# A change to a kernel

A Trainium2 kernel in raw Bass. Each change is traced through the code before it is run; then its result is given, and at the end why.

## The inputs

From the reference program:

~~~python
kernel_name = 'mk_gnn_resnorm_d4_gnn_r64_34cb14'
~~~

The reference program's inputs, by name, type and shape:

~~~text
x: float32 [100000, 128]
src: int32 [50000]
dst: int32 [50000]
edge_attr_64: float32 [50000, 64]
edge_type_64: int32 [50000]
edge_weight1: float32 [50000, 1]
L0_gnn_global_state: float32 [64]
L0_gnn_Wm1: float32 [128, 256]
L0_gnn_bm1: float32 [128]
L0_gnn_Wm2: float32 [128, 128]
L0_gnn_bm2: float32 [128]
L0_gnn_Wu1: float32 [128, 320]
L0_gnn_bu1: float32 [128]
L0_gnn_Wu2: float32 [128, 128]
L0_gnn_bu2: float32 [128]
L0_gnn_ln_g: float32 [128]
L0_gnn_ln_b: float32 [128]
L1_gnn_W: float32 [128, 128]
L1_gnn_att_src: float32 [4, 32]
L1_gnn_att_dst: float32 [4, 32]
L1_gnn_bias: float32 [128]
L2_gnn_v_b: float32 [4, 128, 128]
L2_gnn_a_rb: float32 [64, 4]
L2_gnn_loop_weight: float32 [128, 128]
L3_gnn_W1: float32 [2, 128, 128]
L3_gnn_root1: float32 [128, 128]
L3_gnn_b1: float32 [128]
L3_gnn_W2: float32 [2, 128, 128]
L3_gnn_root2: float32 [128, 128]
L3_gnn_b2: float32 [128]
~~~

## The kernel

This version passes the check below. Parts that the changes do not touch are left out, as marked.

~~~python
from contextlib import ExitStack
import concourse.bass as bass
from concourse import mybir
F32 = mybir.dt.float32
BF16 = mybir.dt.bfloat16
I32 = mybir.dt.int32
ALU = mybir.AluOpType
ACT = mybir.ActivationFunctionType
AX = mybir.AxisListType
P = 128
C = 128
N = 100000
TILES = 392
RING = 7
ET = 2 * RING
ESTEPS = TILES // ET
ED = 64
RELS = 64
BASES = 4
HEADS = 4
HD = C // HEADS
RB = 8
BLOCK = P * RB
BLOCKS = -(-N // BLOCK)
W = 136
HEAD = N
ROWS = -(-(N + P) // BLOCK) * BLOCK
AWAY = float(1 << 22)
PAD_DST = 1 << 21
LOW = 1.0e30
LN_EPS = 1e-5
FIELDS = 4
SORT_COLS = 14
def up_to(eng, sem, count, per=1):
    if isinstance(count, int) and count <= 0:
        return
    eng.wait_ge(sem, count * per)
def edge_steps(eng, body):
    body(0)
    with eng.Fori(1, ESTEPS - 1) as i:
        body(i)
# ... lines 42 to 52 stand in the diff
    with eng.Fori(start, stop) as i:
        for u in range(slots):
            turn(i * slots + u, u, i)
    for k in range(stop * slots, BLOCKS + furthest):
        turn(k, k % slots, k // slots)
def block_rows(block):
    return min(block * BLOCK, N - BLOCK) if isinstance(block, int) else block * BLOCK
def rows_of(table, block, width):
    return table[bass.ds(block_rows(block), BLOCK), :].rearrange("(p j) f -> p (j f)", p=P)
class Chain:
    def __init__(self, eng, sem, per):
        self.eng, self.sem, self.per, self.k, self.item = eng, sem, per, 0, 0
    def start(self, item):
        self.item, self.k = item, 0
    def __call__(self, instruction):
        self.k += 1
        assert self.k <= self.per
        instruction.then_inc(self.sem, 1)
        self.eng.wait_ge(self.sem, self.item * self.per + self.k)
def build(nc, D, out, upto=99):
    with ExitStack() as ctx:
        _build(nc, D, out, ctx, upto)
def _build(nc, D, out, ctx, upto):
    def sb(name, shape, dt=F32, c=ctx):
        return c.enter_context(nc.sbuf_tensor(name, shape, dt))
    def sem(name):
        return ctx.enter_context(nc.semaphore(name))
    class Phase:
        def __init__(self, name):
            self.name, self.sems = name, []
        def __call__(self, what):
            self.sems.append(nc.alloc_semaphore(name=f"{self.name}_{what}"))
            return self.sems[-1]
# ... lines 86 to 97 left out
    K = {}
    for name in ("ident", "ones"):
        K[name] = sb(name, [P, P])
    wload = []
    def weight(name, rows, cols):
        K[name] = sb("w_" + name, [rows, cols])
        wload.append((K[name][:, :], D[name]))
    weight("wm1x", C, C); weight("wm1e", ED, C); weight("wm1g", 64, C)
    weight("wm2", C, C); weight("wu1x", C, C); weight("wu1a", C, C); weight("wu1g", 64, C)
    weight("wu2", C, C); weight("gstate", 64, 1); weight("bm1", C, 1); weight("bu1", C, 1)
    one3 = sb("one3", [3, P], BF16)
    bm2_parts = sb("bm2_parts", [3, C + 1], BF16)
    bu2_parts = sb("bu2_parts", [3, 4 * C], BF16)
    weight("vb", C, BASES * C); weight("loop", C, C)
    weight("sw1", C, 2 * C); weight("root1", C, C); weight("sw2", C, 2 * C); weight("root2", C, C)
    K["wgat"] = sb("w_gat", [C, C + HEADS])
    K["wdst"] = sb("w_dst", [C, HEADS])
    K["wself"] = sb("w_self", [C, HEADS])
    K["atts"] = sb("w_atts", [C, C]); K["attd"] = sb("w_attd", [C, C])
    K["arb"] = sb("w_arb", [P, BASES * RELS])
    for name in ("bm2", "bu2", "ln_g", "ln_b", "gbias", "sb1", "sb2"):
        K[name] = sb("r_" + name, [P, C])
    src = sb("src", [P, TILES], I32)
    dsti = sb("dsti", [P, TILES], I32)
    dst_gather = sb("dst_gather", [P, TILES], I32)
    target = sb("target", [P, TILES], I32)
    keep = sb("keep", [P, TILES])
    reset = sb("reset", [P, TILES])
    etype = sb("etype", [P, TILES])
    eweight = sb("eweight", [P, TILES])
    eweight1 = sb("eweight1", [P, TILES])
    coef = sb("coef", [P, TILES, BASES])
# ... lines 130 to 136 stand in the diff
    seam = {n: sb("seam_" + n, [P, P]) for n in ("tt", "th", "ht", "hh")}
    src_now = [sb(f"src_now{h}", [P, RING], I32) for h in range(2)]
    dst_now = [sb(f"dst_now{h}", [P, RING], I32) for h in range(2)]
    target_now = [sb(f"target_now{h}", [P, RING], I32) for h in range(2)]
    xs = [sb(f"xs{q}", [P, C]) for q in range(RING)]
    acc = [sb(f"acc{q}", [P, W]) for q in range(RING)]
    hrow = sb("hrow", [P, W])
    trow = sb("trow", [P, W])
    psum = [ctx.enter_context(nc.psum_tensor(f"bank{i}", [P, 512], F32)) for i in range(8)]
    dstf = sb("dstf", [P, TILES])
    etypei = sb("etypei", [P, TILES], I32)
    shift_up = sb("shift_up", [P, P])
    shift_down = sb("shift_down", [P, P])
    unsorted = sb("unsorted", [1, 1], I32)
    edges_in, made, order_steps, order_pe = sem("edges_in"), sem("made"), sem("order_steps"), sem("order_pe")
    with ExitStack() as c0:
        falls = sb("falls", [P, TILES], c=c0)
        ends = sb("ends", [P, 6], c=c0)
        block = c0.enter_context(nc.Block())
        @block.sync
        def _(sp):
            for o, i in ((src, D["src"]), (dsti, D["dst"]), (etypei, D["etype"]), (eweight, D["eweight"])):
                sp.dma_start(o[:, :], i).then_inc(edges_in, 16)
        @block.gpsimd
        def _(pool):
            mats = ((K["ident"], 0), (shift_up, -1), (shift_down, 1))
            for m, _ in mats:
                pool.memset(m[:, :], 0.0).then_inc(made, 1)
            pool.wait_ge(made, 3)
            for m, base in mats:
                pool.affine_select(out=m[:, :], in_=m[:, :], compare_op=ALU.not_equal, fill=1.0,
                                   base=base, pattern=[[-1, P]], channel_multiplier=1).then_inc(made, 1)
        @block.vector
        def _(dve):
            n = [0]
            def link(ins):
                n[0] += 1
                ins.then_inc(order_steps, 1)
                dve.wait_ge(order_steps, n[0])
# ... lines 176 to 184 left out
            link(dve.tensor_reduce(ends[:, 2:3], falls[:, :], AX.X, ALU.add))
# ... lines 186 to 188 left out
        def _(pe):
# ... lines 190 to 195 left out
    with ExitStack() as c0:
        steps, on, sent_rows, row_in = sorting("steps"), sorting("on"), sorting("sent_rows"), sorting("row_in")
        iotas, counted, ranked, now_ready = sorting("iotas"), sorting("counted"), sorting("ranked"), sorting("now_ready")
        row = sb("sort_row", [P, TILES], c=c0)
# ... lines 200 to 214 left out
        def _(pool):
# ... lines 216 to 242 left out
        def _(dve):
            n = [0]
            def link(ins):
                n[0] += 1
                ins.then_inc(steps, 1)
                dve.wait_ge(steps, n[0])
# ... lines 249 to 252 left out
            with dve.If(n_unsorted > 0):
                dve.wait_ge(iotas, 2)
                link(dve.tensor_scalar(runs_[:, :], runs_[:, :], 0.0, -0.5, ALU.is_lt, ALU.add))
                for g in range(TILES // SORT_COLS):
                    cols = slice(g * SORT_COLS, (g + 1) * SORT_COLS)
# ... lines 258 to 260 left out
                    link(dve.tensor_reduce(rank[:, cols], grid[:, :, :], AX.X, ALU.add))
                before = n[0]
                per = 2 + 3 * (TILES // SORT_COLS)
                with dve.Fori(0, P) as r:
                    k = [0]
                    def link_r(ins):
                        k[0] += 1
                        ins.then_inc(steps, 1)
                        dve.wait_ge(steps, r * per + (before + k[0]))
                    dve.wait_ge(row_in, r * 16 + 16)
                    link_r(dve.tensor_copy(row[:, :], rowi[:, :]))
                    link_r(dve.tensor_scalar(bound[:, :], dstf[:, :], runs_[:, bass.ds(r, 1)], None, ALU.add))
                    for g in range(TILES // SORT_COLS):
                        cols = slice(g * SORT_COLS, (g + 1) * SORT_COLS)
                        link_r(dve.tensor_tensor(grid[:, :, :], all_(row), own(bound, cols), ALU.is_lt))
                        link_r(dve.tensor_reduce(counts[:, :], grid[:, :, :], AX.X, ALU.add))
# ... lines 277 to 292 left out
    with ExitStack() as c0:
        ZB = 7
        zero = sb("zero", [P, RB * W], c=c0)
# ... lines 296 to 300 left out
        row_loads = [(K[n], D[n]) for n in ("bm2", "bu2", "ln_g", "ln_b", "gbias", "sb1", "sb2", "atts", "attd", "arb")]
        n_w = len(wload) + 1 + len(row_loads)
        @block.sync
        def _(sp):
# ... lines 305 to 310 left out
        def _(act):
            act.wait_ge(const_done, 1)
            dst = AGG.rearrange("(b p j) f -> p b (j f)", p=P, j=RB)
            for b in range(0, ROWS // BLOCK, ZB):
                act.dma_start(dst[:, b:b + ZB, :],
                              zero[:, :].unsqueeze(1).to_broadcast([P, ZB, RB * W])).then_inc(zeroed, 16)
            act.wait_ge(zeroed, 16 * (ROWS // BLOCK // ZB))
        @block.gpsimd
        def _(pool):
# ... lines 320 to 324 left out
        def _(dve):
            n = [0]
            def link(ins):
                n[0] += 1
                ins.then_inc(prep, 1)
                dve.wait_ge(prep, n[0])
# ... lines 331 to 333 left out
            link(dve.memset(half[:, :], -0.5))
# ... lines 335 to 375 left out
            for bias, o in ((K["bm2"], [bm2_parts[:, 0:C]]), (K["bu2"], [bu2_parts[:, j * C:(j + 1) * C] for j in range(4)])):
                rest, part, whole = [t[0:3, 0:C] for t in tf[0:3]]
                link(dve.tensor_copy(rest, bias[0:3, :]))
# ... lines 379 to 386 left out
            for name, o in (("atts", K["wgat"][:, C:]), ("attd", K["wdst"][:, :])):
                link(dve.tensor_tensor(K[name][:, :], K["wgat"][:, 0:C], K[name][:, :], ALU.mult))
                link(dve.tensor_reduce(o, K[name][:, :].rearrange("p (h d) -> p h d", h=HEADS), AX.X, ALU.add))
# ... lines 390 to 394 left out
        def _(pe):
# ... lines 396 to 410 left out
    def edges(name, kind, table, s):
# ... lines 412 to 418 left out
        with c:
# ... lines 420 to 428 left out
            if kind == "mlp":
# ... lines 430 to 439 left out
            LAG = 1 if kind == "mlp" else 0
            LAG_SUM = 2 if kind == "mlp" else 0
            if kind == "mlp":
                @block.sync
                def _(sp):
                    def load_from(attributes):
                        def body(i):
                            for h in range(2):
                                up_to(sp, turned, i * ET - ET + (h + 1) * RING if not isinstance(i, int) or i else 0)
# ... lines 449 to 457 left out
            def _(pool):
# ... lines 459 to 473 left out
                def body(i):
                    for h in range(2):
                        last = isinstance(i, int) and i == ESTEPS - 1 and h == 1
# ... lines 477 to 498 left out
            def _(pe):
                def turn(i, u, t):
# ... lines 501 to 503 left out
                    if kind == "mlp":
# ... lines 505 to 523 left out
                def message(u, t):
                    k = u % 2
                    x_t = xt[k]
                    pe.wait_ge(zt_ready if kind == "mlp" else xt_ready, t + 1)
                    up_to(pe, msg_read, t - 1)
                    if kind == "mlp":
# ... lines 530 to 541 left out
                def body(i):
                    for u in range(ET):
# ... lines 544 to 546 left out
                        elif not (isinstance(i, int) and i == ESTEPS - 1):
                            turn(i + 1, 0, t + 1)
                        if kind == "mlp":
                            hidden(u, t)
                        if not (isinstance(t, int) and t < LAG):
# ... lines 552 to 556 left out
            def _(act):
                def relu(u, t):
# ... lines 559 to 561 left out
                    act.activation(zt[k][:, :], psum[2 + k][:, 0:C], ACT.Relu,
                                   bias=bias_m[:, 0:1]).then_inc(zt_ready, 1)
                def body(i):
                    for u in range(ET):
                        t, k = i * ET + u, u % 2
                        act.wait_ge(turned, t + 1)
                        up_to(act, hid_ready if kind == "mlp" else msg_ready, t - 1)
                        n = 2 * C if two else C
                        act.activation(xt[k][:, 0:n], psum[k][:, 0:n], ACT.Copy).then_inc(xt_ready, 1)
                        if kind == "mlp" and not (isinstance(t, int) and t < LAG):
# ... lines 572 to 580 left out
            def _(dve):
                steps = {"mlp": 10, "gat": 9, "bases": 3, "spline1": 2, "spline2": 2}[kind]
                link = Chain(dve, step_sem, steps)
                def column(tensor, t):
                    return tensor[:, bass.ds(t, 1)]
                def coefficients(i, n):
# ... lines 587 to 599 left out
                    else:
                        link(dve.tensor_reduce(coef[:, lo, b], prod[:, :, :], AX.X, ALU.add))
                def body(i):
                    for u in range(ET):
                        t, k = i * ET + u, u % 2
                        if kind == "mlp":
# ... lines 606 to 610 left out
                        elif not (isinstance(t, int) and t < LAG_SUM):
                            add(i, u - LAG_SUM, t - LAG_SUM)
                        if kind == "mlp" and 1 <= u <= 10:
                            coefficients(i, u - 1)
                def add(i, u, t):
# ... lines 616 to 618 left out
                    if kind != "mlp":
# ... lines 620 to 625 left out
                    if kind == "mlp":
# ... lines 627 to 653 left out
                def weigh_bases(i, u, t):
                    msg, o = psum[4 + u % 2], run[u % 2][:, :]
                    dve.wait_ge(msg_ready, t + 1)
                    for b in range(BASES):
                        m, cf = msg[:, b * C:(b + 1) * C], coef[:, bass.ds(t, 1), b]
                        if b == 0:
                            dve.tensor_scalar(o, m, cf, None, ALU.mult).then_inc(step_sem, 1)
                            if not (isinstance(t, int) and t == 0):
# ... lines 662 to 678 left out
        loaded, joined, copied, written, steps2 = s("seam_loaded"), s("seam_joined"), s("seam_copied"), s("seam_written"), s("seam_steps")
        spread_rows, exped = s("seam_rows"), s("seam_exp")
        c = ExitStack()
        with c:
# ... lines 683 to 691 left out
            def _(sp):
# ... lines 693 to 696 left out
            def _(pe):
# ... lines 698 to 710 left out
            def _(dve):
                n = [0]
                def link(ins):
                    n[0] += 1
                    ins.then_inc(steps2, 1)
                    dve.wait_ge(steps2, n[0])
                if two:
# ... lines 718 to 728 left out
                    for a, (m_t, m_h) in enumerate((("tt", "th"), ("ht", "hh"))):
                        for b, m in enumerate((m_t, m_h)):
                            link(dve.tensor_tensor(mx[:, :, :], psum[2 + b][:, :].rearrange("p (h j) -> p h j", h=HEADS),
                                                   mask[m][:, :].unsqueeze(1).to_broadcast([P, HEADS, P]), ALU.add))
                            link(dve.tensor_reduce(sm[:, 2 + b, :], mx[:, :, :], AX.X, ALU.max))
# ... lines 734 to 738 left out
                    for o, i, f in ((tr, tail, ft), (hrow, hrow, fh)):
                        link(dve.tensor_tensor(heads(o[:, 0:C]), heads(i[:, 0:C]), spread(f, HD), ALU.mult))
                        ins = dve.tensor_tensor(o[:, C:C + 4], i[:, C:C + 4], f, ALU.mult)
                        if o is tr:
                            link(ins)
                        else:
                            ins.then_inc(exped, 1)
# ... lines 746 to 748 left out
                    dve.tensor_copy(trow[:, 0:width], psum[0][:, 0:width]).then_inc(copied, 1)
                else:
                    dve.wait_ge(joined, 1)
                    dve.tensor_copy(trow[:, 0:width], psum[0][:, 0:width]).then_inc(copied, 1)
            if two:
                @block.scalar
                def _(act):
                    act.wait_ge(exped, 1)
                    act.activation(sm[:, 8:10, :], sm[:, 6:8, :], ACT.Exp).then_inc(copied, 1)
            @block.gpsimd
            def _(pool):
                pool.wait_ge(copied, 2 if two else 1)
                pool.wait_ge(loaded, 16)
                for row, index in ((trow, t_index), (hrow, h_index)):
                    pool.indirect_dma_start(AGG, bass.IndirectOffsetOnAxis(ap=index[:, 0:1], axis=0), row[:, :], None,
                                            bounds_check=ROWS - 1, oob_is_err=False).then_inc(written, 16)
                pool.wait_ge(written, 32)
    def node_phase(name, kind, x_in, x_res, x_out):
        own = Phase(name)
        nodes(name, kind, x_in, x_res, x_out, own)
        own.end()
    def nodes(name, kind, x_in, x_res, x_out, s):
        mlp, gat, res, norm = kind == "mlp", kind == "gat", kind == "spline2", kind != "spline1"
        SLOTS = 6
        x_got = [s(f"x_got{u}") for u in range(SLOTS)]
        a_got = [s(f"a_got{u}") for u in range(SLOTS)]
        r_got = [s(f"r_got{u}") for u in range(SLOTS)] if res else None
        stored = [s(f"stored{u}") for u in range(SLOTS)]
        turned, xt_ready, o_ready = s("turned"), s("xt_ready"), s("o_ready")
        y_ready, v_ready, r_ready, out_ready = s("y_ready"), s("v_ready"), s("r_ready"), s("out_ready")
        step_sem, pool_steps, a_used = s("steps"), s("pool_steps"), s("a_used")
        if mlp:
# ... lines 781 to 788 stand in the diff
            w_applied = s("w_applied")
            d_ready, e_ready, w_ready, a_weighed = s("d_ready"), s("e_ready"), s("w_ready"), s("a_weighed")
            score_steps, weigh_steps = s("score_steps"), s("weigh_steps")
        c = ExitStack()
        with c:
            def ring(what, width, n=SLOTS):
                return [sb(f"{name}_{what}{u}", [P, width], c=c) for u in range(n)]
            X, A, Y = ring("X", RB * C), ring("A", RB * W), ring("Y", RB * C)
            if gat or res:
                B = ring("B", RB * C)
            if res:
                R = ring("R", RB * C)
            xt = [ring(f"xt{k}_", 512, 2) for k in range(2)]
            if mlp:
                at = [ring(f"at{k}_", 512, 2) for k in range(2)]
                rt = [ring(f"rt{k}_", 512, 2) for k in range(2)]
                L = ring("L", RB * C)
                degree = sb(f"{name}_degree", [P, RB], c=c)
                inverse = ring("inverse", RB, 2)
            if gat:
                g_small = sb(f"{name}_gs", [P, 4, RB * HEADS], c=c)
# ... lines 810 to 821 stand in the diff
            halves = lambda t, h: rows3(t)[:, 4 * h:4 * h + 4, :]
            bank3 = lambda b: psum[b][:, :].rearrange("p (j f) -> p j f", j=4)
            per_row = lambda r: r[:, :].unsqueeze(1).to_broadcast([P, RB, C])
            out_bank = lambda u, h: (6 if mlp or u % 2 == 0 else 2) + h
            OUT = L if mlp else Y
            ACT_ROWS = 5 if mlp else RB
            @block.sync
            def _(sp):
                def load_a(b, u, i):
                    up_to(sp, a_turned if mlp else a_used, b - SLOTS + 1, 2 if mlp else 1)
                    sp.dma_start(A[u][:, :], rows_of(AGG, b, W)).then_inc(a_got[u], 16)
                def load_x(b, u, i):
                    if mlp:
                        up_to(sp, y_ready, b - SLOTS + 1, 2)
                        up_to(sp, xl_ready, b - SLOTS + 1)
                    elif gat:
                        up_to(sp, turned, b - SLOTS + 1, 2)
                        up_to(sp, xb_ready, b - SLOTS + 1)
                    elif kind == "rgcn":
                        up_to(sp, v_ready, b - SLOTS + 1)
                    else:
                        up_to(sp, turned, b - SLOTS + 1, 2)
                    sp.dma_start(X[u][:, :], rows_of(x_in, b, C)).then_inc(x_got[u], 16)
                    if res:
                        up_to(sp, xb_ready, b - SLOTS + 1)
                        sp.dma_start(R[u][:, :], rows_of(x_res, b, C)).then_inc(r_got[u], 16)
                def store(b, u, i):
                    sp.wait_ge(out_ready, b + 1)
                    if mlp:
                        sp.wait_ge(pool_out_ready, b + 1)
                    if isinstance(b, int) and b == BLOCKS - 1:
                        sp.wait_ge(stored[(u - 1) % SLOTS], 16 * ((b - 1) // SLOTS + 1))
                    sp.dma_start(rows_of(x_out, b, C), OUT[u][:, :]).then_inc(stored[u], 16)
                pipeline(sp, SLOTS, *{"mlp": [(0, load_a), (2, load_x), (8, store)],
                                      "gat": [(0, load_a), (0, load_x), (5, store)]}
                         .get(kind, [(0, load_a), (0, load_x), (5, store)]))
                for u in range(SLOTS):
# ... lines 859 to 875 stand in the diff
                    pool.tensor_tensor(rows3(B[u]), rows3((R if res else X)[u]), per_row(K["sb2" if res else "gbias"]), ALU.add)\
                        .then_inc(xb_ready, 1)
                def add_ln_b(b, u, i):
                    pool.wait_ge(x_got[u], (i + 1) * 16)
                    up_to(pool, stored[u], i, 16)
                    pool.tensor_tensor(rows3(L[u]), rows3(X[u]), per_row(K["ln_b"]), ALU.add).then_inc(xl_ready, 1)
                def weigh_edges(b, u, i):
                    pool.wait_ge(w_ready, b + 1)
# ... lines 884 to 889 stand in the diff
                def scale_half(b, u, i):
                    pool.wait_ge(inv_ready, b + 1)
                    v = sums3(A[u])[:, 0:4, 0:C]
# ... lines 893 to 913 stand in the diff
                    pe.wait_ge(x_got[u], (i + 1) * 16)
                    for h in range(2):
                        up_to(pe, xt_ready, (b - 1) * 2 + h + 1)
                        for j in range(4):
                            q = pe.transpose(psum[h][:, j * P:(j + 1) * P], X[u][:, (4 * h + j) * C:(4 * h + j + 1) * C],
                                             K["ident"][:, :])
                        q.then_inc(turned, 1)
                def turn_a(b, u, i):
                    for h in range(2):
                        pe.wait_ge(a_scaled[h], b + 1)
                        up_to(pe, at_ready, (b - 1) * 2 + h + 1)
                        for j in range(4):
                            q = pe.transpose(psum[2 + h][:, j * P:(j + 1) * P],
                                             A[u][:, (4 * h + j) * W:(4 * h + j) * W + C], K["ident"][:, :])
                        q.then_inc(a_turned, 1)
                def hidden(b, u, i):
                    for h in range(2):
                        pe.wait_ge(xt_ready, b * 2 + h + 1)
                        pe.wait_ge(at_ready, b * 2 + h + 1)
                        up_to(pe, rt_ready, (b - 1) * 2 + h + 1)
                        pe.matmul(psum[4 + h][:, :], K["wu1x"][:, :], xt[u % 2][h][:, :], start=True, stop=False)
                        pe.matmul(psum[4 + h][:, :], K["wu1a"][:, :], at[u % 2][h][:, :], start=False, stop=True)\
                            .then_inc(hid_ready, 1)
                def output(b, u, i):
                    w = {"mlp": K["wu2"][:, :], "gat": K["wgat"][:, 0:C], "rgcn": K["loop"][:, :],
                         "spline1": K["root1"][:, :], "spline2": K["root2"][:, :]}[kind]
                    lhs, ready = (rt, rt_ready) if mlp else (xt, xt_ready)
                    for h in range(2):
                        pe.wait_ge(ready, b * 2 + h + 1)
                        up_to(pe, y_ready, (b - (1 if mlp else 2)) * 2 + h + 1)
                        if gat and h == 0:
                            up_to(pe, d_ready, b - 1)
                        bank = out_bank(u, h)
                        if mlp:
                            pe.matmul(psum[bank][:, :], one3[:, :], bu2_parts[:, :], start=True, stop=False)
                        for j in range(4):
                            q = pe.matmul(psum[bank][:, j * C:(j + 1) * C], lhs[u % 2][h][:, j * P:(j + 1) * P], w,
                                          start=not mlp, stop=not mlp or j == 3)
                            if gat:
                                r = 4 * h + j
                                q = pe.matmul(psum[4 + u % 2][:, r * HEADS:(r + 1) * HEADS], lhs[u % 2][h][:, j * P:(j + 1) * P],
                                              K["wself"][:, :], start=True, stop=True)
                        q.then_inc(o_ready, 1)
                if mlp:
                    pipeline(pe, SLOTS, (0, turn_x), (0, turn_a), (1, hidden), (2, output))
                else:
                    pipeline(pe, SLOTS, (0, turn_x), (1, output))
            @block.scalar
            def _(act):
                def copy_x(b, u, i):
                    for h in range(2):
                        act.wait_ge(turned, b * 2 + h + 1)
                        up_to(act, hid_ready if mlp else o_ready, (b - 2) * 2 + h + 1)
                        act.activation(xt[u % 2][h][:, :], psum[h][:, :], ACT.Copy).then_inc(xt_ready, 1)
                def copy_a(b, u, i):
                    for h in range(2):
                        act.wait_ge(a_turned, b * 2 + h + 1)
                        up_to(act, hid_ready, (b - 2) * 2 + h + 1)
                        act.activation(at[u % 2][h][:, :], psum[2 + h][:, :], ACT.Copy).then_inc(at_ready, 1)
                def relu(b, u, i):
                    for h in range(2):
                        act.wait_ge(hid_ready, b * 2 + h + 1)
                        up_to(act, o_ready, (b - 2) * 2 + h + 1)
                        act.activation(rt[u % 2][h][:, :], psum[4 + h][:, :], ACT.Relu, bias=bias_u[:, 0:1])\
                            .then_inc(rt_ready, 1)
                def exp(b, u, i):
                    act.wait_ge(d_ready, b + 1)
                    up_to(act, w_ready, b - 1)
# ... lines 982 to 991 stand in the diff
                    pipeline(act, SLOTS, (0, copy_x), (0, copy_a), (3, normalise(0, Y, n1_ready)), (1, relu),
                             (5, normalise(1, L, out_ready)))
                elif gat:
                    pipeline(act, SLOTS, (0, copy_x), (1, exp), (4, normalise(0, Y, out_ready)))
                elif norm:
                    pipeline(act, SLOTS, (0, copy_x), (3, normalise(0, Y, out_ready)))
                else:
                    pipeline(act, SLOTS, (0, copy_x))
# ... lines 1000 to 1019 stand in the diff
                    dve.tensor_scalar(degree[:, :].unsqueeze(2), sums3(A[u])[:, :, C:C + 1], 1.0, None, ALU.max)\
                        .then_inc(degree_ready, 1)
                    dve.wait_ge(degree_ready, b + 1)
                    up_to(dve, a_scaled[0], b - 1)
                    dve.reciprocal(inv[:, :], degree[:, :]).then_inc(inv_ready, 1)
                    dve.wait_ge(inv_ready, b + 1)
                    dve.tensor_copy(invdeg[:, bass.ds(b, 1), :], inv[:, :].unsqueeze(1))
# ... lines 1027 to 1048 stand in the diff
                    steps = Chain(dve, score_steps, 5)
                    steps.start(b)
                    es, me, mx = g_small[:, 0, :], g_small[:, 1, :], g_small[:, 2, :]
                    diff, sc = g_diff[u % 2], psum[4 + u % 2][:, 0:n_]
                    s_e, m_e = sums3(A[u])[:, :, C:C + 4], sums3(A[u])[:, :, C + 4:C + 8]
                    dve.wait_ge(a_got[u], (i + 1) * 16)
                    steps(dve.tensor_scalar(by_row(me), s_e, 0.0, -LOW, ALU.is_equal, ALU.mult))
                    dve.wait_ge(o_ready, b * 2 + 2)
                    dve.tensor_tensor(by_row(me), by_row(me), m_e, ALU.add)
                    steps(dve.tensor_scalar(es, sc, 0.2, None, ALU.mult))
                    steps(dve.tensor_tensor(es, sc, es, ALU.max))
                    steps(dve.tensor_tensor(mx, me, es, ALU.max))
                    steps(dve.tensor_tensor(diff[:, 0, :], me, mx, ALU.subtract))
                    dve.tensor_tensor(diff[:, 1, :], es, mx, ALU.subtract).then_inc(d_ready, 1)
                def weights(b, u, i):
                    steps = Chain(dve, weigh_steps, 3)
                    steps.start(b)
                    ce, cs = g_exp[u % 2][:, 0, :], g_exp[u % 2][:, 1, :]
                    total, own_w = g_small[:, 3, :], g_own[:, :]
                    dve.wait_ge(e_ready, b + 1)
                    steps(dve.tensor_tensor(by_row(total), sums3(A[u])[:, :, C:C + 4], by_row(ce), ALU.mult))
                    steps(dve.tensor_tensor(total, total, cs, ALU.add))
                    steps(dve.reciprocal(total, total))
                    up_to(dve, a_weighed, b - 1)
                    dve.tensor_tensor(own_w, cs, total, ALU.mult)
                    dve.tensor_tensor(g_edges[u % 2][:, :], ce, total, ALU.mult).then_inc(w_ready, 1)
                    dve.wait_ge(w_ready, b + 1)
                    up_to(dve, stored[u], i, 16)
                    for h in range(2):
                        ins = dve.tensor_tensor(Y[u][:, h * 512:(h + 1) * 512].rearrange("p (q d) -> p q d", d=HD),
                                                psum[out_bank(u, h)][:, :].rearrange("p (q d) -> p q d", d=HD),
                                                own_w[:, h * 16:(h + 1) * 16].unsqueeze(2).to_broadcast([P, 16, HD]), ALU.mult)
                        ins.then_inc(y_ready, 1)
                def add_edges(b, u, i):
                    link.start(b)
                    dve.wait_ge(a_weighed, b + 1)
                    dve.wait_ge(y_ready, b * 2 + 2)
# ... lines 1086 to 1092 stand in the diff
                    dve.wait_ge(a_got[u], (i + 1) * 16)
                    up_to(dve, stored[u], i, 16)
                    if kind == "rgcn":
                        for h in range(2):
                            dve.wait_ge(o_ready, b * 2 + h + 1)
                            ins = dve.tensor_tensor(halves(Y[u], h), bank3(out_bank(u, h)), sums3(A[u])[:, 4 * h:4 * h + 4, 0:C],
                                                    ALU.add)
                            ins.then_inc(y_ready, 1)
                        dve.wait_ge(y_ready, b * 2 + 2)
# ... lines 1102 to 1108 stand in the diff
                        if j % 4 == 0:
                            dve.wait_ge(o_ready, b * 2 + h + 1)
                        ins = dve.scalar_tensor_tensor(
                            Y[u][:, j * C:(j + 1) * C], A[u][:, j * W:j * W + C], invdeg[:, bass.ds(b, 1), j],
                            psum[out_bank(u, h)][:, (j % 4) * C:(j % 4 + 1) * C], ALU.mult, ALU.add)
                        if j % 4 == 3:
                            ins.then_inc(y_ready, 1)
                    dve.wait_ge(y_ready, b * 2 + 2)
                    if kind == "spline1":
                        dve.sem_inc(a_used, 1)
                        dve.tensor_tensor(rows3(Y[u]), rows3(Y[u]), per_row(K["sb1"]), ALU.add).then_inc(out_ready, 1)
                    else:
                        dve.wait_ge(xb_ready, b + 1)
# ... lines 1122 to 1130 stand in the diff
                else:
                    pipeline(dve, SLOTS, (0, add_sums))
    edge_phase("e0", "mlp", D["x"])
    if upto < 1: return
    node_phase("n0", "mlp", D["x"], None, X1)
    if upto < 2: return
    edge_phase("e1", "gat", X1)
    if upto < 3: return
    node_phase("n1", "gat", X1, None, X2)
    if upto < 4: return
    edge_phase("e2", "bases", X2)
    node_phase("n2", "rgcn", X2, None, X3)
    if upto < 5: return
    edge_phase("e3", "spline1", X3)
    node_phase("n3", "spline1", X3, None, HT)
    if upto < 6: return
    edge_phase("e4", "spline2", HT)
    node_phase("n4", "spline2", HT, X3, out)
def _layout(x, src, dst, edge_attr_64, edge_type_64, edge_weight1, L0_gnn_global_state, L0_gnn_Wm1, L0_gnn_bm1,
            L0_gnn_Wm2, L0_gnn_bm2, L0_gnn_Wu1, L0_gnn_bu1, L0_gnn_Wu2, L0_gnn_bu2, L0_gnn_ln_g, L0_gnn_ln_b,
            L1_gnn_W, L1_gnn_att_src, L1_gnn_att_dst, L1_gnn_bias, L2_gnn_v_b, L2_gnn_a_rb, L2_gnn_loop_weight,
            L3_gnn_W1, L3_gnn_root1, L3_gnn_b1, L3_gnn_W2, L3_gnn_root2, L3_gnn_b2):
    import numpy as np
    def runs(a, fill):
        a = np.asarray(a)
        a = a.reshape(a.shape[0], -1)
        a = np.pad(a, ((0, P * TILES - a.shape[0]), (0, 0)), constant_values=fill)
        return a.reshape(P, -1)
    A = np.asarray
    wm1, wu1 = A(L0_gnn_Wm1), A(L0_gnn_Wu1)
    side = lambda w: A(w).transpose(1, 0, 2).reshape(C, -1)
    d = dict(x=A(x), src=runs(src, 0), dst=runs(dst, PAD_DST), etype=runs(edge_type_64, 0),
             eweight=runs(edge_weight1, 0), eattr=runs(edge_attr_64, 0),
# ... lines 1164 to 1167 left out
             ln_g=A(L0_gnn_ln_g), ln_b=A(L0_gnn_ln_b), wgat=A(L1_gnn_W), atts=A(L1_gnn_att_src).reshape(-1),
# ... lines 1169 to 1183 left out
~~~

## The check

Each version is built for the chip and then run in the instruction-level simulator with its race detector on. The run must end, and the outputs must be finite and agree with the reference within bounds. A version can fail by a data race, a semaphore race, a deadlock, NaN or inf, wrong values, a read of memory that it has not written, or a refusal by the build. The simulator fills memory that was never written with NaN and refuses most reads of bytes that still belong to an earlier tile. The race detector takes semaphore waits and drains, with what follows from them, as order. Queue order serves between TensorE's matmuls and transposes, except in the row-tile case below; on another engine it does not order a compute instruction's write after an earlier compute instruction's read, whatever the distance. It also counts as data races, when nothing orders them, two engines on one PSUM bank and 32-partition quadrant, reads included; two matmuls from different row tiles of one tiling mode into one bank and quadrant; and two Pool instructions in which different Q7 cores both read or both write the same 16 partitions, the cores being counted from each operand's start partition. A wait on an engine's compute instruction covers its earlier compute instructions. Most reads of SBUF or PSUM bytes last written under another tensor's name are refused, padding included.

## Change 1, to the kernel above

~~~diff
--- before.py
+++ after.py
@@ -42,11 +42,11 @@
     body(ESTEPS - 1)
 def pipeline(eng, slots, *stages):
     def turn(k, u, i):
-        for lag, stage in stages:
+        for lag, stage, *more in stages:
             b = k - lag
-            if not isinstance(b, int) or 0 <= b < BLOCKS:
+            if not isinstance(b, int) or 0 <= b < BLOCKS + sum(more):
                 stage(b, (u - lag) % slots, i + (u - lag) // slots)
-    furthest = max(lag for lag, _ in stages)
+    furthest = max(lag for lag, *_ in stages)
     start, stop = -(-(furthest + slots) // slots), BLOCKS // slots
     for k in range(start * slots):
         turn(k, k % slots, k // slots)
@@ -130,7 +130,7 @@
     invdeg = sb("invdeg", [P, BLOCKS, RB])
     bias_m = sb("bias_m", [C, 1])
     bias_u = sb("bias_u", [C, 1])
-    half = sb("half", [P, RB])
+    half = sb("half", [P, 2 * RB])
     iota_r = sb("iota_r", [P, RELS])
     t_index = sb("t_index", [P, 1], I32)
     h_index = sb("h_index", [P, 1], I32)
@@ -781,8 +781,8 @@
             a_scaled = [s(f"a_scaled{h}") for h in range(2)]
             pool_on, inv_ready, pool_out_ready = s("pool_on"), s("inv_ready"), s("pool_out_ready")
             a_turned, at_ready, hid_ready, rt_ready = s("a_turned"), s("at_ready"), s("hid_ready"), s("rt_ready")
-            n1_ready, xl_ready, v2_ready, r2_ready = s("n1_ready"), s("xl_ready"), s("v2_ready"), s("r2_ready")
-            step_sem2, pool_steps2, degree_ready = s("steps2"), s("pool_steps2"), s("degree_ready")
+            n1_ready, xl_ready, gained, l_ready = s("n1_ready"), s("xl_ready"), s("gained"), s("l_ready")
+            degree_ready = s("degree_ready")
         if gat or res:
             xb_ready = s("xb_ready")
         if gat:
@@ -810,12 +810,14 @@
                 g_edges = [sb(f"{name}_ge{k}", [P, RB * HEADS], c=c) for k in range(2)]
                 g_diff = [sb(f"{name}_gd{k}", [P, 2, RB * HEADS], c=c) for k in range(2)]
                 g_exp = [sb(f"{name}_gx{k}", [P, 2, RB * HEADS], c=c) for k in range(2)]
-            stat = [[sb(f"{name}_stat{q}{k}", [P, RB, 6], c=c) for k in range(2)] for q in range(2)]
-            tmp = [sb(f"{name}_tmp{q}", [P, 3, RB], c=c) for q in range(2)]
-            msum = [ring(f"msum{q}_", RB) for q in range(2)]
-            var = [ring(f"var{q}_", RB) for q in range(2)]
-            rstd = [ring(f"rstd{q}_", RB) for q in range(2)]
-            shift = [ring(f"shift{q}_", RB) for q in range(2)]
+            ROUND = 2 * RB if mlp else RB
+            stat = [sb(f"{name}_stat{k}", [P, ROUND, 6], c=c) for k in range(2)]
+            tmp = sb(f"{name}_tmp", [P, 3, ROUND], c=c)
+            msum, var, rstd, shift = ring("msum", ROUND), ring("var", ROUND), ring("rstd", ROUND), ring("shift", ROUND)
+            def in_round(r):
+                if not mlp or not isinstance(r, int):
+                    return slice(0, ROUND)
+                return slice(0 if r < BLOCKS else RB, ROUND if r >= 2 else RB)
             block = c.enter_context(nc.Block())
             rows3 = lambda t: t[:, :].rearrange("p (j f) -> p j f", j=RB)
             sums3 = lambda t: t[:, :].rearrange("p (j w) -> p j w", w=W)
@@ -859,17 +861,14 @@
                     sp.wait_ge(stored[u], 16 * ((BLOCKS - 1 - u) // SLOTS + 1))
             @block.gpsimd
             def _(pool):
-                links = [Chain(pool, pool_steps, 2), Chain(pool, pool_steps2, 2) if mlp else None]
-                def rstd_of(q):
-                    def stage(b, u, i):
-                        link = links[q]
-                        link.start(b)
-                        pool.wait_ge((v_ready, v2_ready)[q] if q else v_ready, b + 1)
-                        link(pool.tensor_tensor(rstd[q][u][:, :], var[q][u][:, :], half[:, :], ALU.pow))
-                        link(pool.tensor_tensor(msum[q][u][:, :], msum[q][u][:, :], half[:, :], ALU.mult))
-                        pool.tensor_tensor(shift[q][u][:, :], msum[q][u][:, :], rstd[q][u][:, :], ALU.mult)\
-                            .then_inc((r_ready, r2_ready)[q] if q else r_ready, 1)
-                    return stage
+                def roots(r, u, i):
+                    w = in_round(r)
+                    link = Chain(pool, pool_steps, 2)
+                    link.start(r)
+                    pool.wait_ge(v_ready, r + 1)
+                    link(pool.tensor_tensor(rstd[u][:, w], var[u][:, w], half[:, w], ALU.pow))
+                    link(pool.tensor_tensor(msum[u][:, w], msum[u][:, w], half[:, w], ALU.mult))
+                    pool.tensor_tensor(shift[u][:, w], msum[u][:, w], rstd[u][:, w], ALU.mult).then_inc(r_ready, 1)
                 def add_bias(b, u, i):
                     up_to(pool, a_used, b - SLOTS + 1)
                     pool.wait_ge((r_got if res else x_got)[u], (i + 1) * 16)
@@ -884,6 +883,7 @@
                     v = sums3(A[u])[:, :, 0:C].rearrange("p j (h d) -> p j h d", h=HEADS)
                     pool.tensor_tensor(v, v, g_edges[u % 2][:, :].rearrange("p (j h) -> p j h", h=HEADS).unsqueeze(3)
                                        .to_broadcast([P, RB, HEADS, HD]), ALU.mult).then_inc(w_applied, 1)
+                    pool.wait_ge(xb_ready, b + 1)
                     pool.wait_ge(w_applied, b + 1)
                     v = sums3(A[u])[:, :, 0:C]
                     pool.tensor_tensor(v, v, rows3(B[u]), ALU.add).then_inc(a_weighed, 1)
@@ -893,21 +893,23 @@
                     pool.tensor_tensor(v, v, inverse[u % 2][:, 0:4].unsqueeze(2).to_broadcast([P, 4, C]), ALU.mult)\
                         .then_inc(a_scaled[0], 1)
                 def normalise_rest(b, u, i):
-                    pool.wait_ge(r2_ready, b + 1)
+                    pool.wait_ge(r_ready, b + 3)
                     pool.sem_inc(pool_on, 1)
+                    v = (u + 2) % SLOTS
                     for j in range(ACT_ROWS, RB):
                         row = L[u][:, j * C:(j + 1) * C]
-                        ins = pool.tensor_scalar(row, row, rstd[1][u][:, j:j + 1], shift[1][u][:, j:j + 1], ALU.mult, ALU.add)
+                        ins = pool.tensor_scalar(row, row, rstd[v][:, RB + j:RB + j + 1], shift[v][:, RB + j:RB + j + 1],
+                                                 ALU.mult, ALU.add)
                     ins.then_inc(pool_out_ready, 1)
                 if mlp:
-                    pipeline(pool, SLOTS, (0, scale_half), (3, rstd_of(0)), (5, rstd_of(1)), (5, normalise_rest),
+                    pipeline(pool, SLOTS, (0, scale_half), (3, roots, 2), (5, normalise_rest),
                              (1, add_ln_b))
                 elif gat:
-                    pipeline(pool, SLOTS, (2, weigh_edges), (3, rstd_of(0)), (0, add_bias))
+                    pipeline(pool, SLOTS, (2, weigh_edges), (3, roots), (0, add_bias))
                 elif res:
-                    pipeline(pool, SLOTS, (0, add_bias), (1, rstd_of(0)))
+                    pipeline(pool, SLOTS, (0, add_bias), (1, roots))
                 elif norm:
-                    pipeline(pool, SLOTS, (1, rstd_of(0)))
+                    pipeline(pool, SLOTS, (1, roots))
             @block.tensor
             def _(pe):
                 def turn_x(b, u, i):
@@ -982,10 +984,12 @@
                     act.activation(g_exp[u % 2][:, :, :], g_diff[u % 2][:, :, :], ACT.Exp).then_inc(e_ready, 1)
                 def normalise(q, o, ready):
                     def stage(b, u, i):
-                        act.wait_ge(r2_ready if q else r_ready, b + 1)
+                        act.wait_ge(r_ready, b + (3 if q else 1))
+                        v = (u + 2) % SLOTS if q else u
                         for j in range(ACT_ROWS if q else RB):
                             ins = act.activation(o[u][:, j * C:(j + 1) * C], o[u][:, j * C:(j + 1) * C], ACT.Identity,
-                                                 bias=shift[q][u][:, j:j + 1], scale=rstd[q][u][:, j:j + 1])
+                                                 bias=shift[v][:, q * RB + j:q * RB + j + 1],
+                                                 scale=rstd[v][:, q * RB + j:q * RB + j + 1])
                         ins.then_inc(ready, 1)
                     return stage
                 if mlp:
@@ -1000,20 +1004,20 @@
             @block.vector
             def _(dve):
                 link = Chain(dve, step_sem, {"mlp": 4, "gat": 4, "rgcn": 5, "spline1": 0, "spline2": 4}[kind])
-                def statistics(link, q, b, u, y):
-                    st = stat[q][u % 2]
-                    for j in range(RB):
-                        ins = dve.bn_stats(st[:, j, :], y[:, j * C:(j + 1) * C])
+                def statistics(link, r, u, *rows):
+                    w, st = in_round(r), stat[u % 2]
+                    for k, y in rows:
+                        for j in range(RB):
+                            ins = dve.bn_stats(st[:, k * RB + j, :], y[:, j * C:(j + 1) * C])
                     link(ins)
-                    s_, d_, dd, m2 = msum[q][u][:, :], tmp[q][:, 0, :], tmp[q][:, 1, :], tmp[q][:, 2, :]
-                    me, mo, ve, vo = st[:, :, 1], st[:, :, 4], st[:, :, 2], st[:, :, 5]
+                    s_, d_, dd, m2 = msum[u][:, w], tmp[:, 0, w], tmp[:, 1, w], tmp[:, 2, w]
+                    me, mo, ve, vo = st[:, w, 1], st[:, w, 4], st[:, w, 2], st[:, w, 5]
                     dve.tensor_tensor(s_, me, mo, ALU.add)
                     dve.tensor_tensor(m2, ve, vo, ALU.add)
                     link(dve.tensor_tensor(d_, me, mo, ALU.subtract))
                     link(dve.tensor_tensor(dd, d_, d_, ALU.mult))
                     link(dve.scalar_tensor_tensor(m2, dd, C / 4.0, m2, ALU.mult, ALU.add))
-                    dve.tensor_scalar(var[q][u][:, :], m2, 1.0 / C, LN_EPS, ALU.mult, ALU.add)\
-                        .then_inc(v2_ready if q else v_ready, 1)
+                    dve.tensor_scalar(var[u][:, w], m2, 1.0 / C, LN_EPS, ALU.mult, ALU.add).then_inc(v_ready, 1)
                 def scale_sums(b, u, i):
                     inv = inverse[u % 2]
                     dve.wait_ge(a_got[u], (i + 1) * 16)
@@ -1027,22 +1031,26 @@
                     v = sums3(A[u])[:, 4:, 0:C]
                     dve.tensor_tensor(v, v, inv[:, 4:].unsqueeze(2).to_broadcast([P, 4, C]), ALU.mult)\
                         .then_inc(a_scaled[1], 1)
-                def first_norm(b, u, i):
-                    link.start(b)
-                    dve.wait_ge(x_got[u], (i + 1) * 16)
-                    for h in range(2):
-                        dve.wait_ge(o_ready, b * 2 + h + 1)
-                        dve.tensor_tensor(halves(Y[u], h), bank3(6 + h), halves(X[u], h), ALU.add).then_inc(y_ready, 1)
-                    dve.wait_ge(y_ready, b * 2 + 2)
-                    statistics(link, 0, b, u, Y[u])
-                def second_norm(b, u, i):
-                    link2 = Chain(dve, step_sem2, 6)
-                    link2.start(b)
-                    dve.wait_ge(n1_ready, b + 1)
-                    link2(dve.tensor_tensor(rows3(Y[u]), rows3(Y[u]), per_row(K["ln_g"]), ALU.mult))
-                    dve.wait_ge(xl_ready, b + 1)
-                    link2(dve.tensor_tensor(L[u][:, :], Y[u][:, :], L[u][:, :], ALU.add))
-                    statistics(link2, 1, b, u, L[u])
+                def both_norms(r, u, i):
+                    b2, u2 = r - 2, (u - 2) % SLOTS
+                    first, second = not isinstance(r, int) or r < BLOCKS, not isinstance(r, int) or r >= 2
+                    link.start(r)
+                    if second:
+                        dve.wait_ge(n1_ready, b2 + 1)
+                        dve.tensor_tensor(rows3(Y[u2]), rows3(Y[u2]), per_row(K["ln_g"]), ALU.mult).then_inc(gained, 1)
+                    if first:
+                        dve.wait_ge(x_got[u], (i + 1) * 16)
+                        for h in range(2):
+                            dve.wait_ge(o_ready, r * 2 + h + 1)
+                            dve.tensor_tensor(halves(Y[u], h), bank3(6 + h), halves(X[u], h), ALU.add).then_inc(y_ready, 1)
+                    if second:
+                        dve.wait_ge(gained, b2 + 1)
+                        dve.wait_ge(xl_ready, b2 + 1)
+                        dve.tensor_tensor(L[u2][:, :], Y[u2][:, :], L[u2][:, :], ALU.add).then_inc(l_ready, 1)
+                        dve.wait_ge(l_ready, b2 + 1)
+                    if first:
+                        dve.wait_ge(y_ready, r * 2 + 2)
+                    statistics(link, r, u, *([(0, Y[u])] if first else []), *([(1, L[u2])] if second else []))
                 n_ = RB * HEADS
                 by_row = lambda v: v.rearrange("p (j h) -> p j h", h=HEADS)
                 def scores(b, u, i):
@@ -1086,7 +1094,7 @@
                     ins = dve.tensor_tensor(rows3(Y[u]), rows3(Y[u]), sums3(A[u])[:, :, 0:C], ALU.add)
                     ins.then_inc(a_used, 1)
                     dve.wait_ge(a_used, b + 1)
-                    statistics(link, 0, b, u, Y[u])
+                    statistics(link, b, u, (0, Y[u]))
                 def add_sums(b, u, i):
                     if norm:
                         link.start(b)
@@ -1102,7 +1110,7 @@
                         dve.sem_inc(a_used, 1)
                         dve.wait_ge(x_got[u], (i + 1) * 16)
                         link(dve.scalar_tensor_tensor(Y[u][:, :], Y[u][:, :], 0.0, X[u][:, :], ALU.max, ALU.add))
-                        statistics(link, 0, b, u, Y[u])
+                        statistics(link, b, u, (0, Y[u]))
                         return
                     for j in range(RB):
                         h = j // 4
@@ -1122,9 +1130,9 @@
                         ins = dve.tensor_tensor(Y[u][:, :], Y[u][:, :], B[u][:, :], ALU.add)
                         ins.then_inc(a_used, 1)
                         dve.wait_ge(a_used, b + 1)
-                        statistics(link, 0, b, u, Y[u])
+                        statistics(link, b, u, (0, Y[u]))
                 if mlp:
-                    pipeline(dve, SLOTS, (0, scale_sums), (5, second_norm), (3, first_norm))
+                    pipeline(dve, SLOTS, (0, scale_sums), (3, both_norms, 2))
                 elif gat:
                     g_own = sb(f"{name}_go", [P, RB * HEADS], c=c)
                     pipeline(dve, SLOTS, (2, weights), (1, scores), (3, add_edges))
~~~

### Trace

**Step 1. The hunks in order.**
- `pipeline`: a stage tuple may carry a third entry that lengthens its range of `b`; `furthest` is still the largest lag.
- `half`: widened from 8 to 16 columns.
- Semaphores: `v2_ready`, `r2_ready`, `steps2` and `pool_steps2` go; `gained` and `l_ready` come.
- Buffers: `stat`, `tmp`, `msum`, `var`, `rstd` and `shift` become single sets, 16 wide for `mlp`; `in_round` picks columns.
- Pool: `rstd_of` becomes `roots`; `weigh_edges` gains a wait on `xb_ready`; `normalise_rest` waits `r_ready` at `b + 3`; the stage list has `(3, roots, 2)`.
- ScalarE: `normalise` waits `r_ready` at `b + 3` for `q` = 1 and reads slot `(u + 2) % SLOTS`.
- VectorE: `both_norms` replaces `first_norm` and `second_norm`; its stage is `(3, both_norms, 2)`.

**Step 2. Trip counts of `pipeline`.** `BLOCKS` is ceil(100000 / 1024) = 98 and `SLOTS` is 6, so `stop` is 16. The unchanged tail reads `for k in range(stop * slots, BLOCKS + furthest):`. A stage with lag 3 and extra 2 accepts 0 ≤ b < 100. Does every engine's `k` run far enough to reach b = 99?
- Pool: lags 0, 3, 5, 1 give `furthest` = 5, so k runs to 102. `roots` sees r = k - 3 up to 99, and the guard admits 98 and 99.
- ScalarE: lags 0, 0, 3, 1, 5 give k up to 102. `normalise(1)` sees b up to 97.
- VectorE: the list is `(0, scale_sums), (3, both_norms, 2)`, so `furthest` = 3. Then k runs over 96..100, and r = k - 3 ends at 97.

The removed list had `(5, second_norm)`, which made `furthest` 5 there. `sum(more)` enters the guard only, not `furthest`. So `both_norms` is never called with r = 98 or 99 on VectorE.

**Step 3. What the missing rounds leave undone.** `v_ready` rises once per call of `statistics`, through `dve.tensor_scalar(var[u][:, w], ...).then_inc(v_ready, 1)`. Calls r = 0..97 bring it to 98.

Pool at k = 101 calls `roots` with r = 98: `pool.wait_ge(v_ready, r + 1)` asks for 99. Does anything else printed increment `v_ready` in this phase? It is created per phase by `s("v_ready")`, and the only incrementing line in the `mlp` path is the one in `statistics`. The count stays at 98 and Pool stops.

ScalarE at k = 101 calls `normalise(1)` for b = 96, which waits `r_ready` ≥ 99. `r_ready` ends at 98, after `roots` of r = 97. ScalarE stops too, so `out_ready` stays at 96. SP's `store` of block 96 waits `out_ready` ≥ 97 and stops. The `n0` block cannot end.

**Step 4. Is an earlier hang possible in the new order?** For a middle trip k, VectorE round r = k - 3 needs `n1_ready` ≥ r - 1, which ScalarE gives at its own trip k - 2. It needs `o_ready` of block k - 3, which TensorE issues at trip k - 1 after `relu` of that block at ScalarE trip k - 2. It also needs `xl_ready` of block k - 5, given by Pool at trip k - 4. ScalarE's `normalise(1)` of block k - 5 wants `r_ready` = k - 2, the value `normalise(0)` of k - 3 already waited for. No cycle appears before the tail.

**Step 5. Head rounds.** For r = 0 and 1 `second` is false and `in_round` gives columns 0..7. From r = 2 both halves are used. The loop starts at `start` = 2, k = 12, r = 9, so symbolic rounds really are full. `rstd` columns 8..12 are read by `normalise(1)` and 13..15 by `normalise_rest`, at b = 0 from slot 2, written by `roots` of r = 2. `half` is filled whole by `dve.memset(half[:, :], -0.5)`.

**Step 6. Could a race come before the hang?** `Chain` for `mlp` allows 4 links, and `statistics` makes 4: the last `bn_stats`, `d_`, `dd`, `m2`. The `link` on the last `bn_stats` covers the earlier ones. `tmp` is rewritten in round r + 1 after that round's first `link`, whose wait covers the previous round's read of `m2`.

Does `msum[u]` or `var[u]` get rewritten at r + 6 while Pool reads it? Round r + 6 waits `n1_ready` ≥ r + 5, which follows `r_ready` ≥ r + 5, after `roots` of r. Closed.

Does `rstd[u]` get rewritten while ScalarE reads it for `normalise(1)` of block r - 2? That stage is at ScalarE trip r + 3, before `normalise(0)` of r + 4 at trip r + 7, whose `n1_ready` reached Pool through `v_ready`. Closed.

`Y[u]` is rewritten at r after its last reader, the `L` addition of round r - 4, which `dve.wait_ge(l_ready, b2 + 1)` completed. The gain on `Y[u2]` is awaited through `gained` before that addition. The statistics' reads of `L[u2]` and `Y[u]` follow the waits on `l_ready` and `y_ready`. ScalarE's rows 0..4 and Pool's rows 5..7 of `L` are disjoint, as before.

**Step 7. Remaining places.** For `gat`, `pool.wait_ge(xb_ready, b + 1)` stands at trip b + 2, while `add_bias` of block b was issued at trip b, so it is met. Other kinds pass no extra, so their trip counts agree with the old code where `furthest` is unchanged. Space: for `mlp`, `stat` stays 768 bytes per partition, `tmp` 192, the four rings 1536; `half` grows by 32. Pool operands are all SBUF, which agrees with the Trainium skill page "PSUM — Partial Sum Buffer" that GpSimd cannot reach PSUM.

**Step 8. Weighing.** The certain fault is the short VectorE range: `v_ready` stops at 98 while `roots` of r = 98 asks for 99, on every schedule. No race or illegal operand was found earlier. The forecast is a hang at the end of the first node phase.

Verdict before the run: it deadlocks (chance of passing: 3 in 100).

### Result

The version deadlocked.

~~~text
DeadlockException: Deadlock detected!
simulate(): machine quiescent with 18 timeline(s) still parked — deadlock:
  core 0 I-3525: parked on SemWait { wait: SyncWait { sync_type: semaphore, id: 135, ant_name: Some("n0_out_ready"), wait_mode: sem_ge_imm, wait_value: Some(97), wait_reg: None }, receive_overhead_ns: 0 }
  core 0 I-3917: parked on SemWait { wait: SyncWait { sync_type: semaphore, id: 133, ant_name: Some("n0_v_ready"), wait_mode: sem_ge_imm, wait_value: Some(99), wait_reg: None }, receive_overhead_ns: 35 }
  core 0 I-5669: parked on SemWait { wait: SyncWait { sync_type: semaphore, id: 134, ant_name: Some("n0_r_ready"), wait_mode: sem_ge_imm, wait_value: Some(99), wait_reg: None }, receive_overhead_ns: 8 }
[cut]
~~~

## Trying a fix

Steps 2 and 3 found this. Pool's `roots` is parked on `n0_v_ready` 99, ScalarE on `n0_r_ready` 99, SP's `store` on `n0_out_ready` 97; the rest is cut. VectorE needs rounds 98 and 99, so `furthest` must count each stage's extra entry.

~~~diff
--- before.py
+++ after.py
@@ -47,5 +47,5 @@
             if not isinstance(b, int) or 0 <= b < BLOCKS + sum(more):
                 stage(b, (u - lag) % slots, i + (u - lag) // slots)
-    furthest = max(lag for lag, *_ in stages)
+    furthest = max(lag + sum(more) for lag, _, *more in stages)
     start, stop = -(-(furthest + slots) // slots), BLOCKS // slots
     for k in range(start * slots):
~~~

VectorE's `furthest` becomes 5, so k reaches 102 and `both_norms` reaches r = 99, lifting `v_ready` to 100. `start` stays 2 and `stop` 16; Pool's `furthest` stays 5 and no other list changes. In rounds 98 and 99 only columns 8 to 15 are used, and the `n1_ready` waits still guard slot reuse. No space is added. A fault that the hang hid, in the tail or a later phase, is the remaining risk. Chance of passing: 88 in 100.

The patched version passed the check.

The run confirms that counting the extra entry in `furthest` removes the deadlock: all phases end, with no race and values within bounds; the patched version was not run on a chip. The patch cures the fault. It adds no wait and gives up no part of the change. The guard and the range now agree for every printed stage list, so no other place needs mending.

## Why change 1 failed

A wait is met only if the increments posted to its semaphore add up to what the wait asks for; the rule comes from the code's own counts. Before the change the stage `(5, second_norm)` kept VectorE's range long enough for every block. The Trainium skill's "Debugging Trainium Hangs" names an unsatisfiable semaphore wait as a cause of hangs, so a chip would hang as well (not run).

The trace in hindsight. Steps 2 and 3 decided it and hold: step 2 compared the last `k` of Pool, ScalarE and VectorE, and step 3 followed the missing rounds to the waits. The patched version, which differs only in `furthest`, settles for the simulator the doubts that steps 4 to 7 closed: a cycle in the new order, reuse of `msum`, `var` and `rstd`, and the added `xb_ready` wait. The finding rests on printed lines, with no guess.

To carry over. When a stage's range is lengthened in a shared pipeline helper, recompute the last loop index for each engine's own stage list, and check that the engine that posts a semaphore makes as many calls as the waiting engine counts on.
